# Degree counting on the tensor engine moved to 32-partition quarters of the DEG bank, with row totals counted in pairs

A Trainium2 kernel in raw Bass, reviewed for correctness before it was run.

## The reference

~~~python
import numpy as np
import jax
import jax.numpy as jnp
def _softmax(x, axis=-1):
    return jax.nn.softmax(x, axis=axis)
def _gelu(x):
    return jax.nn.gelu(x, approximate=True)
def _silu(x):
    return jax.nn.silu(x)
def _sigmoid(x):
    return jax.nn.sigmoid(x)
def _layernorm(x, axis=-1, eps=1e-05):
    m = jnp.mean(x, axis=axis, keepdims=True)
    v = jnp.var(x, axis=axis, keepdims=True)
    return (x - m) / jnp.sqrt(v + eps)
def _scatter_add(tgt, idx, src, axis=0):
    return tgt.at[idx].add(src)
def _segment_sum(src, seg, n):
    return jax.ops.segment_sum(src, seg, n)
kernel_name = 'mk_adj_preln_d4_adj_r2_ef943c'
def setup_inputs(seed: int=0):
    np.random.seed(seed)
    _w = jnp.asarray
    def _rec_inputs():
        import jax
        import jax.numpy as jnp
        _gk = jax.random.key(seed)
        x = -0.000929 + 1 * jax.random.normal(jax.random.fold_in(_gk, 1), (8192, 64), jnp.float32)
        _a = jax.random.bernoulli(jax.random.fold_in(_gk, 2), 0.000488281, (8192, 8192))
        _a = jnp.logical_or(_a, jnp.eye(8192, dtype=bool))
        _af = _a.astype(jnp.float32)
        _af = _af * jax.random.uniform(jax.random.fold_in(_gk, 3), (8192, 8192), jnp.float32, 0.05, 1)
        adj = _af
        return (x, adj)
    x, adj = _rec_inputs()
    def _L0_gnn_setup():
        import jax, jax.numpy as jnp
        import numpy as np
        P_DROP = 0.1
        key = jax.random.key(seed)
        k1, k2, k3 = jax.random.split(key, 3)
        N, D = (8192, 64)
        x = jax.random.normal(k1, (N, D), dtype=jnp.float32)
        adj = jax.random.uniform(k2, (N, N), dtype=jnp.float32)
        u = jax.random.uniform(k3, (N, D), dtype=jnp.float32)
        return {'x': x, 'adj': adj, 'u': u}
    _L0_gnn_all = _L0_gnn_setup()
    _L0_gnn_in = {k: v for k, v in _L0_gnn_all.items() if k in ('u',)}
    del _L0_gnn_all
    def _L1_gnn_setup():
        import jax, jax.numpy as jnp
        import numpy as np
        N, D_IN, D_OUT = (8192, 64, 64)
        AVG_DEG = 32.0
        L2_EPS = 1e-12
        key = jax.random.key(seed)
        kx, ka, kw, kb = jax.random.split(key, 4)
        X = jax.random.normal(kx, (N, D_IN), dtype=jnp.float32)
        adj = (jax.random.uniform(ka, (N, N)) < AVG_DEG / N).astype(jnp.float32)
        bound = 1.0 / np.sqrt(2 * D_IN)
        W = jax.random.uniform(kw, (2 * D_IN, D_OUT), dtype=jnp.float32, minval=-bound, maxval=bound)
        b = jax.random.uniform(kb, (D_OUT,), dtype=jnp.float32, minval=-bound, maxval=bound)
        return {'X': X, 'adj': adj, 'W': W, 'b': b}
    _L1_gnn_all = _L1_gnn_setup()
    _L1_gnn_in = {k: v for k, v in _L1_gnn_all.items() if k in ('W', 'b')}
    del _L1_gnn_all
    def _L2_gnn_setup():
        import jax, jax.numpy as jnp
        import numpy as np
        N = 8192
        IN_C = 64
        OUT_C = 64
        key = jax.random.key(seed)
        k1, k2, k3 = jax.random.split(key, 3)
        g_data = jax.random.normal(k1, (N, IN_C), dtype=jnp.float32)
        g_adj = jax.random.uniform(k2, (N, N), dtype=jnp.float32)
        bound = 1.44 * np.sqrt(6.0 / (IN_C + OUT_C))
        W = jax.random.uniform(k3, (IN_C, OUT_C), dtype=jnp.float32, minval=-bound, maxval=bound)
        return {'g_data': g_data, 'g_adj': g_adj, 'W': W}
    _L2_gnn_all = _L2_gnn_setup()
    _L2_gnn_in = {k: v for k, v in _L2_gnn_all.items() if k in ('W',)}
    del _L2_gnn_all
    def _L3_gnn_setup():
        import jax, jax.numpy as jnp
        import numpy as np
        N = 8192
        F = 64
        O = 64
        key = jax.random.key(seed)
        k1, k2, k3 = jax.random.split(key, 3)
        features = jax.random.normal(k1, (N, F), dtype=jnp.float32)
        adj = jax.random.uniform(k2, (N, N), dtype=jnp.float32)
        W = jax.random.normal(k3, (O, 2 * F), dtype=jnp.float32)
        return {'features': features, 'adj': adj, 'W': W}
    _L3_gnn_all = _L3_gnn_setup()
    _L3_gnn_in = {k: v for k, v in _L3_gnn_all.items() if k in ('W',)}
    del _L3_gnn_all
    return {'x': x, 'adj': adj, 'L0_gnn_u': _L0_gnn_in['u'], 'L1_gnn_W': _L1_gnn_in['W'], 'L1_gnn_b': _L1_gnn_in['b'], 'L2_gnn_W': _L2_gnn_in['W'], 'L3_gnn_W': _L3_gnn_in['W']}
def reference(x, adj, L0_gnn_u, L1_gnn_W, L1_gnn_b, L2_gnn_W, L3_gnn_W):
    import jax
    import jax.numpy as jnp
    def _L0_gnn_ref(x, adj, u):
        import jax, jax.numpy as jnp
        import numpy as np
        P_DROP = 0.1
        keep = (u >= P_DROP).astype(x.dtype)
        x_drop = x * keep / (1.0 - P_DROP)
        return jnp.matmul(adj, x_drop)
    def _L1_gnn_ref(X, adj, W, b):
        import jax, jax.numpy as jnp
        import numpy as np
        N, D_IN, D_OUT = (8192, 64, 64)
        AVG_DEG = 32.0
        L2_EPS = 1e-12
        deg = jnp.clip(jnp.sum(adj, axis=1, keepdims=True) + 1.0, 1.0, None)
        h_neigh = (adj @ X + X) / deg
        concat = jnp.concatenate([X, h_neigh], axis=1)
        z = concat @ W + b
        out = jax.nn.relu(z)
        norm = jnp.linalg.norm(out, axis=1, keepdims=True)
        return out / jnp.maximum(norm, L2_EPS)
    def _L2_gnn_ref(g_data, g_adj, W):
        import jax, jax.numpy as jnp
        import numpy as np
        N = 8192
        IN_C = 64
        OUT_C = 64
        n = g_adj.shape[0]
        a = g_adj + jnp.eye(n, dtype=g_adj.dtype)
        deg = a.sum(axis=1)
        dinv = jnp.where(deg > 0, deg ** (-0.5), 0.0)
        a_norm = dinv[:, None] * a * dinv[None, :]
        out = a_norm @ g_data
        out = out @ W
        return out
    def _L3_gnn_ref(features, adj, W):
        import jax, jax.numpy as jnp
        import numpy as np
        N = 8192
        F = 64
        O = 64
        deg = jnp.sum(adj, axis=1, keepdims=True)
        neigh = adj @ features / (deg + 1.0)
        data = jnp.concatenate([features, neigh], axis=-1)
        return data @ W.T
    h = jnp.maximum(_layernorm(x, axis=-1), 0.0)
    x = x + _L0_gnn_ref(h, adj, L0_gnn_u)
    h = jnp.maximum(_layernorm(x, axis=-1), 0.0)
    x = x + _L1_gnn_ref(h, adj, L1_gnn_W, L1_gnn_b)
    h = jnp.maximum(_layernorm(x, axis=-1), 0.0)
    x = x + _L2_gnn_ref(h, adj, L2_gnn_W)
    h = jnp.maximum(_layernorm(x, axis=-1), 0.0)
    x = x + _L3_gnn_ref(h, adj, L3_gnn_W)
    return x
_drawn_inputs = setup_inputs
def setup_inputs(seed=0):
    import zlib
    import numpy as np
    out = dict(_drawn_inputs(seed))
    spreads = {}
    factors = {'L1_gnn_b': 4.111}
    for name, (base, spread) in spreads.items():
        noise = np.random.default_rng([zlib.crc32(name.encode()), seed]).standard_normal(out[name].shape)
        drawn = base * np.exp(spread * noise) if base else spread * noise
        out[name] = jnp.asarray(drawn.astype(out[name].dtype))
    for name, factor in factors.items():
        out[name] = (out[name] * factor).astype(out[name].dtype)
    return out
~~~

## The kernel before

This version passed the check below.

Parts that the change does not touch are left out, as marked.

~~~python
from contextlib import ExitStack
import concourse.bass as bass
from concourse import mybir
N = 8192
F = 64
P = 128
TILES = N // P
ROWS = 16
LAST = ROWS - 1
TPR = TILES // ROWS
COLS = TPR * P
FEATS = TPR * F
UNIT = TPR * COLS
RING = 12
QUARTERS = 4
HEAD = 4
LAYERS = 4
P_DROP = 0.1
LN_EPS = 1e-5
L2_EPS = 1e-12
LEAST_DEGREE = 2.0 ** -100
SINGLES = [list(range(LAST, b, -1)) for b in range(ROWS)]
PE_SUMS = [SINGLES[b][1:7 - b] for b in range(6)] + [[]] * (ROWS - 6)
DVE_SUMS = [[g for g in SINGLES[b] + list(range(b)) if g not in PE_SUMS[b]] for b in range(ROWS)]
FIRST_A = (((3, 1), (1, 1)), ((3, 2), (2, 1)), ((3, 3), (2, 2)))
FIRST_C = (((0, 0), (1, 0)), ((3, 0), (2, 0)))
SECOND_D = (((1, 0), (0, 0)), ((2, 0), (3, 0)), ((1, 1), (3, 1)), ((2, 1), (3, 2)), ((2, 2), (3, 3)))
def upper(job):
    return LAST - 1 - job[0], LAST - job[1]
def lower(job):
    return job
HEAD_PLACE = {2: upper, 3: lower}
GROUPS_AFTER = {b: [] for b in range(HEAD, ROWS)}
for quad in range(3):
    pending = list(range(4 * quad + 3))
    for b in range(4 * quad + 4, 4 * quad + 8):
        share = -(-len(pending) // (4 * quad + 8 - b))
        GROUPS_AFTER[b] = [(quad, r) for r in pending[:share]]
        pending = pending[share:]
FINAL_ROWS = [0, 1, 14, 13, 12] + list(range(2, 12))
GROUPS = [qr for b in range(HEAD, ROWS) for qr in GROUPS_AFTER[b]] + [(3, r) for r in FINAL_ROWS]
def group_sources(quad, r):
    return [g for g in range(4 * quad, 4 * quad + 4) if g > r]
ORDER = (list(range(ROWS)), list(range(LAST, -1, -1)), list(range(ROWS)),
         [0, 1, 15, 14, 13, 12] + list(range(2, 12)))
def rank(layer, b):
    return layer * ROWS + ORDER[layer].index(b)
PARTS = ([(1, b) for b in range(LAST)] + [(2, b) for b in range(LAST - 1, -1, -1)] +
         [(3, b) for b in range(LAST)])
TURNS_LATE = {4: [0], 5: [1, 2], 6: [3, 4]} | {b: [b - 2] for b in range(7, ROWS)}
TURNS = ([(1, b) for b in (14, 13, 12, 11, 15, 10, 9, 8, 7, 6, 5, 4, 3, 2, 1, 0)] +
        [(3, b) for b in range(ROWS)])
BANK_UP = {13: 0, 12: 2, 11: 4, 14: 3, 10: 1}
for b in range(9, -1, -1):
    BANK_UP[b] = BANK_UP[b + 5]
BANK_DOWN = {3: 0, 1: 3, 2: 2, 0: 4} | {b: (1, 0, 2)[(b - HEAD) % 3] for b in range(HEAD, ROWS)}
LATE_GROUP = sum(len(GROUPS_AFTER[b]) for b in range(HEAD, LAST))
LATE_BANKS = (BANK_DOWN[LAST - 2], BANK_DOWN[LAST - 1], 3, 4)
# ... lines 59 to 75 left out
LOADS = loads_in_order()
RING_LOADS = [key for key in LOADS if key[0] != "diag"]
PLACE = {key: n for n, key in enumerate(RING_LOADS)}
DIAGS = {key: n for n, key in enumerate(key for key in LOADS if key[0] == "diag")}
# ... lines 80 to 86 left out
FREED = {key: n for n, key in enumerate(units_let_go())}
SUMMED = {key: n for n, key in enumerate((1, b, g) for b in range(ROWS) for g in DVE_SUMS[b])}
PROLOGUE = (3, 2, 1, 0)
ADDED = [1, 3, 2, 0] + list(range(HEAD, ROWS))
USED = [b for b in ADDED if b > 0]
def gnn_stack(nc, x_in, u_in, stream_in, w1_in, b1_in, w2_in, w3_in, x_out):
    fp32 = mybir.dt.float32
    ALU = mybir.AluOpType
    ACT = mybir.ActivationFunctionType
    X = mybir.AxisListType.X
    ctx = ExitStack()
    with ctx:
        def sbuf(name, shape):
            return ctx.enter_context(nc.sbuf_tensor(name, shape, fp32))
        def psum(name, shape):
            return ctx.enter_context(nc.psum_tensor(name, shape, fp32))
        def sem(name):
            return ctx.enter_context(nc.semaphore(name))
        x = sbuf("x", [P, TILES * F])
        states = sbuf("states", [P, TILES * 2 * F])
        h = [states[:, :].rearrange("p (t l f) -> p t l f", l=2, f=F)[:, :, i] for i in range(2)]
        ring = [sbuf(f"ring{i}", [P, UNIT]) for i in range(RING)]
        diag = [sbuf(f"diag{i}", [P, UNIT]) for i in range(2)]
        y = sbuf("y", [P, ROWS * COLS])
        u = y[:, 2 * FEATS:2 * FEATS + TILES * F]
        row_sum = sbuf("row_sum", [P, UNIT])
        row_total = [sbuf(f"row_total{i}", [P, 2 * COLS]) for i in range(2)]
        z_sb = sbuf("z_sb", [P, FEATS])
        centred = sbuf("centred", [P, FEATS])
        squares = sbuf("squares", [P, FEATS])
        scaled = [sbuf(f"scaled{i}", [P, FEATS]) for i in range(2)]
        ident = sbuf("ident", [P, P])
        picker = sbuf("picker", [P, 2 * F - 1])
        degree_rows = sbuf("degree_rows", [P, COLS])
        below = sbuf("below", [P, LAYERS, F])
        bias = sbuf("bias", [P, F])
        mean = sbuf("mean", [P, TILES // QUARTERS])
        to_root = sbuf("to_root", [P, TILES // QUARTERS])
        rooted = sbuf("rooted", [P, TILES // QUARTERS])
        inverse = sbuf("inverse", [P, TILES // QUARTERS])
        deg_to_root = sbuf("deg_to_root", [P, TILES])
        deg_rooted = sbuf("deg_rooted", [P, TILES])
        degree = sbuf("degree", [P, TILES])
        deg_clipped = sbuf("deg_clipped", [P, TILES])
        deg_clipped_inverse = sbuf("deg_clipped_inverse", [P, TILES])
        deg_inverse = sbuf("deg_inverse", [P, TILES])
        deg_rsqrt = sbuf("deg_rsqrt", [P, TILES])
        acc = [psum(f"acc{i}", [P, COLS]) for i in range(5)]
        Z = psum("Z", [P, FEATS])
        HT = psum("HT", [P, 2 * P])
        DEG = psum("DEG", [P, COLS])
        xu_loaded = [sem(f"xu_loaded{q}") for q in range(QUARTERS)]
        weights_loaded = sem("weights_loaded")
        consts_ready = sem("consts_ready")
        gp_step = sem("gp_step")
        unit_loaded = [sem(f"unit_loaded{i}") for i in range(RING)]
        diag_loaded = [sem(f"diag_loaded{i}") for i in range(2)]
        unit_freed = sem("unit_freed")
        unit_summed = sem("unit_summed")
        diag_used = sem("diag_used")
        diag_plus_one = sem("diag_plus_one")
        diag_freed = sem("diag_freed")
        diag_kept = sem("diag_kept")
        diag_restored = sem("diag_restored")
        head_done = sem("head_done")
        y_copied = sem("y_copied")
        part_copied = sem("part_copied")
        group_folded = sem("group_folded")
        last_copied = sem("last_copied")
        last_zeroed = sem("last_zeroed")
        z_done = sem("z_done")
        z_taken = sem("z_taken")
        total_ready = sem("total_ready")
        total_counted = sem("total_counted")
        deg_copied = sem("deg_copied")
        deg_turned = sem("deg_turned")
        deg_taken = sem("deg_taken")
        hT_done = sem("hT_done")
        hT_copied = sem("hT_copied")
        scaled_ready = sem("scaled_ready")
        sums_ready = sem("sums_ready")
        root_asked = sem("root_asked")
        root_done = sem("root_done")
        dve_step = sem("dve_step")
        h_ready = sem("h_ready")
        out_stored = sem("out_stored")
        block = ctx.enter_context(nc.Block())
        def own(buf, b):
            return buf[:, b * FEATS:(b + 1) * FEATS]
        def own_y(b, half=None):
            rows = slice(0, P) if half is None else slice(half * F, (half + 1) * F)
            return y[rows, b * COLS:(b + 1) * COLS]
        def half_of(bank, half):
            return acc[bank][half * F:(half + 1) * F, :]
        def by_tile(ap):
            return ap.rearrange("p (t f) -> p t f", f=F)
        def of_row(buf, b):
            return buf[:, b * TPR:(b + 1) * TPR]
        def source_tile(buf, k):
            return buf[:, k * COLS:(k + 1) * COLS]
        def slot(key):
            return ring[PLACE[key] % RING]
        def loaded(key):
            return unit_loaded[PLACE[key] % RING], 16 * (PLACE[key] // RING + 1)
# ... lines 191 to 201 left out
        def crossing(unit):
            return (unit[:, 0:3 * (COLS + P)].rearrange("p (k c) -> p k c", k=3)[:, :, 0:P],
                    unit[:, 3 * (COLS + P):UNIT])
        def kept(b):
            at = ADDED.index(b) % 4 * COLS
            return (row_sum[:, at:at + 3 * P].rearrange("p (k c) -> p k c", k=3), row_sum[:, at + 3 * P:at + COLS])
        def diag_unit(b):
            return slot((3, b, b)) if b < HEAD else diag_slot(3, b)
        def diag_unit_arrived(b):
            return loaded((3, b, b)) if b < HEAD else diag_arrived(3, b)
# ... lines 212 to 216 left out
            place = ORDER[layer].index(b) + 1
            return (sums_ready, place) if layer == 1 else (y_copied, place + layer // 2 * ROWS)
        @block.sync
        def _(sp):
            quarter = TILES * F // QUARTERS
            for q in PROLOGUE:
                part = slice(q * quarter, (q + 1) * quarter)
                sp.dma_start(x[:, part], x_in[:, part]).then_inc(xu_loaded[q], 16)
                sp.dma_start(u[:, part], u_in[:, part]).then_inc(xu_loaded[q], 16)
            for key in LOADS:
                if key[0] == "diag":
                    n = DIAGS[key]
                    if n >= 2:
                        sp.wait_ge(diag_freed, n - 1)
                    sp.dma_start(diag[n % 2][:, :], stream_in[key[2], key[2]]).then_inc(diag_loaded[n % 2], 16)
                else:
                    n = PLACE[key]
                    if n >= RING:
                        before = RING_LOADS[n - RING]
                        sp.wait_ge(*freed(before))
                        if before in SUMMED:
                            sp.wait_ge(unit_summed, SUMMED[before] + 1)
                    sp.dma_start(ring[n % RING][:, :],
                                 stream_in[key[1], key[2]]).then_inc(unit_loaded[n % RING], 16)
        @block.gpsimd
        def _(gp):
            nc.gpsimd.memset(own_y(LAST, 1), 0.0).then_inc(gp_step, 1)
            gp.wait_ge(gp_step, 1)
            nc.gpsimd.memset(ident[:, :], 0.0)
            nc.gpsimd.memset(picker[:, :], 0.0)
            nc.gpsimd.memset(below[:, 0, :], 0.0).then_inc(gp_step, 1)
            gp.wait_ge(gp_step, 2)
            nc.gpsimd.memset(picker[:, F - 1:F], 1.0)
            nc.gpsimd.affine_select(out=ident[:, :], in_=ident[:, :], compare_op=ALU.not_equal, fill=1.0,
                                    base=0, pattern=[[-1, P]], channel_multiplier=1)
            nc.gpsimd.affine_select(out=below[:, 0, :], in_=below[:, 0, :], compare_op=ALU.not_equal,
                                    fill=1.0, base=0, pattern=[[-1, F]],
                                    channel_multiplier=1).then_inc(gp_step, 1)
            gp.wait_ge(gp_step, 3)
            nc.gpsimd.affine_select(out=below[:, 0, :], in_=below[:, 0, :], compare_op=ALU.not_equal,
                                    fill=1.0, base=-F, pattern=[[-1, F]],
                                    channel_multiplier=1).then_inc(consts_ready, 1)
            gp.wait_ge(z_done, rank(1, LAST) + 1)
            nc.gpsimd.memset(own_y(LAST, 1), 0.0).then_inc(last_zeroed, 1)
        @block.scalar
        def _(act):
            act.dma_start(below[0:F, 1, :], w1_in[F:2 * F, :]).then_inc(weights_loaded, 16)
            act.dma_start(below[F:2 * F, 1, :], w1_in[0:F, :]).then_inc(weights_loaded, 16)
            act.dma_start(below[0:F, 2, :], w2_in).then_inc(weights_loaded, 16)
            act.dma_start(below[F:2 * F, 2, :], w2_in).then_inc(weights_loaded, 16)
            act.dma_start(below[0:F, 3, :], w3_in[F:2 * F, :]).then_inc(weights_loaded, 16)
            act.dma_start(below[F:2 * F, 3, :], w3_in[0:F, :]).then_inc(weights_loaded, 16)
            act.dma_start(bias[:, :], b1_in.to_broadcast([P, F])).then_inc(weights_loaded, 16)
            roots = 0
            def root(out, in_):
                nonlocal roots
                roots += 1
                act.wait_ge(root_asked, roots)
                nc.scalar.activation(out, in_, ACT.Sqrt).then_inc(root_done, 1)
            def norm_root():
                root(rooted[:, 0:TPR], to_root[:, 0:TPR])
            def degree_root():
                root(deg_rooted[:, :], deg_to_root[:, :])
            def copy_y(b, bank, half):
                nc.scalar.copy(own_y(b, 0), half_of(bank, half)).then_inc(y_copied, 1)
            def copy_y_both(b, low, high):
                nc.scalar.copy(own_y(b, 0), half_of(low, 0))
                nc.scalar.copy(own_y(b, 1), half_of(high, 1)).then_inc(y_copied, 1)
            def copy_part(layer, b, bank, half):
                nc.scalar.copy(own_y(b, 1 if layer == 2 else 0), half_of(bank, half)).then_inc(part_copied, 1)
            def copy_hT(layer, b):
                act.wait_ge(hT_done, TURNS.index((layer, b)) + 1)
                by_parity = own_y(b, 1).rearrange("p (k l n) -> p l k n", k=2, l=2)
                for parity in range(2):
                    turned = HT[parity * F:(parity + 1) * F, :].rearrange("p (k n) -> p k n", k=2)
                    done = nc.scalar.copy(by_parity[:, parity], turned)
                done.then_inc(hT_copied, 1)
            def keep_diag(b):
                act.wait_ge(*diag_unit_arrived(b))
                n = ADDED.index(b)
                if n == 0:
                    act.wait_ge(total_ready, ROWS)
                if n >= 4:
                    act.wait_ge(*restored(ADDED[n - 4]))
                (three, last), (to_three, to_last) = crossing(diag_unit(b)), kept(b)
                nc.scalar.copy(to_three, three)
                nc.scalar.copy(to_last, last).then_inc(diag_kept, 1)
            def restore_diag(b):
                if b == 0:
                    act.wait_ge(head_done, 4 + 1)
                else:
                    act.wait_ge(diag_used, ROWS + USED.index(b) + 1)
                (three, last), (to_three, to_last) = kept(b), crossing(diag_unit(b))
                nc.scalar.copy(to_three, three)
                nc.scalar.copy(to_last, last).then_inc(diag_restored, 1)
            for _ in PROLOGUE:
                root(rooted[:, :], to_root[:, :])
            for b in range(ROWS):
                if b > 0:
                    norm_root()
                if b == LAST:
                    act.wait_ge(total_counted, ROWS)
                    nc.scalar.copy(degree_rows[:, :], DEG[:, :]).then_inc(deg_copied, 1)
                    degree_root()
                    copy_hT(1, 14)
                    copy_hT(1, 13)
                if b > 0:
                    act.wait_ge(*diag_let_go(1, b - 1))
                    act.wait_ge(z_done, rank(0, b - 1) + 1)
                    copy_part(1, b - 1, (b - 1) % 2, 1)
                if b == LAST:
                    copy_hT(1, 12)
                    copy_hT(1, 11)
                if b == 0:
                    act.wait_ge(diag_used, 1)
                else:
                    act.wait_ge(*freed((1, b, b - 1)))
                if b < LAST:
                    copy_y_both(b, b % 2, 2 + b % 2)
                else:
                    copy_y(b, b % 2, 0)
            norm_root()
            act.wait_ge(*diag_let_go(1, LAST))
            nc.scalar.copy(own_y(LAST, 0), half_of(1, 0)).then_inc(last_copied, 1)
            copy_hT(1, LAST)
            for _ in range(4):
                norm_root()
            act.wait_ge(*freed((2, 14, 15)))
            copy_part(2, 14, BANK_UP[14], 1)
            norm_root()
            norm_root()
            act.wait_ge(*freed((2, 13, 14)))
# ... lines 349 to 410 left out
            act.wait_ge(out_stored, 16 * ROWS)
        @block.tensor
        def _(pe):
            def mm(bank, half, layer, J, moving, start, stop):
                return nc.tensor.matmul(half_of(bank, half), h[layer % 2][:, J], moving, start=start, stop=stop)
            def await_unit(key, *layers):
                pe.wait_ge(*loaded(key))
                for layer in layers:
                    pe.wait_ge(*state(layer, key[2]))
            def alone(key, layer, low, high, first, last_low, last_high):
                for k in (0, 2):
                    J = key[2] * TPR + k
                    mm(low, 0, layer, J, source_tile(slot(key), k), first and k == 0, last_low and k == 2)
                    done = mm(high, 1, layer, J + 1, source_tile(slot(key), k + 1),
                              first and k == 0, last_high and k == 2)
                done.then_inc(unit_freed, 1)
            def both(key, layer, bank, first, first_next, last, last_next):
                for k in range(TPR):
                    J = key[2] * TPR + k
                    mm(bank, 0, layer, J, source_tile(slot(key), k), first and k == 0, last and k == TPR - 1)
                    done = mm(bank, 1, layer + 1, J, source_tile(slot(key), k),
                              first_next and k == 0, last_next and k == TPR - 1)
                done.then_inc(unit_freed, 1)
            def both_at_once(key, bank, first, last):
                for k in range(TPR):
                    J = key[2] * TPR + k
                    done = nc.tensor.matmul(acc[bank][:, :], states[:, J * 2 * F:(J + 1) * 2 * F],
                                            source_tile(slot(key), k), start=first and k == 0,
                                            stop=last and k == TPR - 1)
                done.then_inc(unit_freed, 1)
            def finish(layer, b):
                n = rank(layer, b)
                if layer < 3:
                    pe.wait_ge(*gathered(layer, b))
                elif b == LAST:
                    pe.wait_ge(sums_ready, ROWS + 1)
                else:
                    pe.wait_ge(group_folded, GROUPS.index((3, b)) + 1)
                if layer % 2:
                    pe.wait_ge(hT_copied, TURNS.index((layer, b)) + 1)
                if layer == 2 and b == LAST:
                    pe.wait_ge(last_zeroed, 1)
                if n >= 1:
                    pe.wait_ge(z_taken, n)
                for t in range(TPR):
                    mm_z = nc.tensor.matmul(Z[:, t * F:(t + 1) * F], own_y(b)[:, t * P:(t + 1) * P], below[:, layer, :],
                                            start=True, stop=True)
                mm_z.then_inc(z_done, 1)
            def count_unit(key):
                b = key[1]
                pick = picker[:, F - 1 - b:2 * F - 1 - b]
                for k in (0, 2):
                    for half in range(2):
                        nc.tensor.matmul(DEG[half * F:(half + 1) * F, :], pick, source_tile(slot(key), k + half),
                                         start=key == (1, 0, PE_SUMS[0][0]) and k == 0, stop=False)
            def count_total(b):
                pick = picker[:, F - 1 - b:2 * F - 1 - b]
                pe.wait_ge(total_ready, b + 1)
                for half in range(2):
                    mm_d = nc.tensor.matmul(DEG[half * F:(half + 1) * F, :], pick,
                                            row_total[b % 2][:, half * COLS:(half + 1) * COLS],
                                            start=False, stop=b == LAST)
                mm_d.then_inc(total_counted, 1)
            def turn_degrees():
                pe.wait_ge(deg_copied, 1)
                for t in range(TPR):
                    mm_d = nc.tensor.matmul(HT[:, t * ROWS:(t + 1) * ROWS], degree_rows[:, t * P:(t + 1) * P],
                                            below[:, 0, 0:ROWS], start=True, stop=True)
                mm_d.then_inc(deg_turned, 1)
            def turn_own(layer, b):
                n = TURNS.index((layer, b))
                pe.wait_ge(scaled_ready, n + 1)
                if n >= 1:
                    pe.wait_ge(hT_copied, n)
                else:
                    pe.wait_ge(deg_taken, 1)
                for k in range(2):
                    columns = slice(k * P, (k + 1) * P)
                    mm_t = nc.tensor.transpose(HT[:, columns], scaled[n % 2][:, columns], ident[:, :])
                mm_t.then_inc(hT_done, 1)
            def head_first(phase, step, behind=None):
                banks = BANK_UP if phase == 2 else BANK_DOWN
                for k in range(TPR):
                    for half, job in enumerate(step):
                        b, g = HEAD_PLACE[phase](job)
                        key = (phase, b, g)
                        if k == 0:
                            await_unit(key, phase - 1)
                            if b == g:
                                pe.wait_ge(*plus_one(b))
                        done = mm(banks[b], half, phase - 1, g * TPR + k, source_tile(slot(key), k),
                                  k == 0 and job[1] == min(job[0], 1), k == TPR - 1 and job[1] == 0)
                        if k == TPR - 1 and job[1] == 0:
                            done.then_inc(head_done, 1)
                        elif k == TPR - 1 and b == g:
                            done.then_inc(diag_used, 1)
                    if k == 1 and behind is not None:
                        behind()
            def head_second(phase, step, behind=None):
                banks = BANK_UP if phase == 2 else BANK_DOWN
                for k in range(TPR):
                    for half, job in enumerate(step):
                        b, g = HEAD_PLACE[phase](job)
                        key = (phase, b, g)
                        if k == 0:
                            await_unit(key, phase)
                            if b == g:
                                pe.wait_ge(*restored(b))
                        done = mm(banks[b], half, phase, g * TPR + k, source_tile(slot(key), k),
                                  k == 0 and job[1] == 0, k == TPR - 1 and job[1] == job[0])
                        if k == TPR - 1:
                            done.then_inc(unit_freed, 1)
                    if k == 1 and behind is not None:
                        behind()
            def await_group_bank(n):
                before = group_waited_for(n)
                if before is not None:
                    pe.wait_ge(group_folded, before + 1)
                elif n < LATE_GROUP:
                    pe.wait_ge(part_copied, PARTS.index((3, 1)) + 1)
                else:
                    r = LAST - 2 + LATE_BANKS.index(group_bank(n))
                    pe.wait_ge(*gathered(2, r))
                    pe.wait_ge(part_copied, PARTS.index((3, r)) + 1)
            pe.wait_ge(consts_ready, 1)
            for b in range(ROWS):
                low, high = b % 2, 2 + b % 2
                if b >= 2:
                    pe.wait_ge(*gathered(0, b - 2))
                for i, g in enumerate(SINGLES[b]):
                    await_unit((1, b, g), 0)
                    if g in PE_SUMS[b]:
                        count_unit((1, b, g))
                    alone((1, b, g), 0, low, high, i == 0, False, b > 0 and g == b + 1)
                    if i == 0 and b > 0:
                        finish(0, b - 1)
                        count_total(b - 1)
                if b >= 2:
                    pe.wait_ge(part_copied, PARTS.index((1, b - 2)) + 1)
                for g in range(b - 1):
                    await_unit((1, b, g), 0, 1)
                    both((1, b, g), 0, low, b == LAST and g == 0, g == 0, False, False)
                    if b == LAST and g == 0:
                        finish(0, b - 1)
                        count_total(b - 1)
                    if b == LAST and g == 10:
                        count_total(LAST)
                    if b == LAST and g == 11:
                        turn_degrees()
                    if b == LAST and g in (12, 13):
                        turn_own(1, 26 - g)
                pe.wait_ge(*diag_arrived(1, b))
                if b == 0:
                    for k in (0, 2):
                        mm(low, 0, 0, k, source_tile(diag_slot(1, b), k), False, k == 2)
                        done = mm(high, 1, 0, k + 1, source_tile(diag_slot(1, b), k + 1), False, k == 2)
                    done.then_inc(diag_used, 1)
                else:
                    pe.wait_ge(diag_plus_one, b)
                    pe.wait_ge(*state(1, b - 1))
                    for k in range(TPR):
                        used = mm(low, 0, 0, b * TPR + k, source_tile(diag_slot(1, b), k), False, False)
                        done = mm((b - 1) % 2, 1, 1, (b - 1) * TPR + k, source_tile(diag_slot(1, b - 1), k),
                                  b == 1 and k == 0, k == TPR - 1)
                    used.then_inc(diag_used, 1)
                    done.then_inc(diag_freed, 1)
                    if b == LAST:
                        turn_own(1, 12)
                    await_unit((1, b, b - 1), 0, 1)
                    both((1, b, b - 1), 0, low, False, b == 1, True, False)
            turn_own(1, 11)
            pe.wait_ge(weights_loaded, 7 * 16)
            pe.wait_ge(part_copied, PARTS.index((1, 14)) + 1)
            head_first(2, FIRST_A[0], behind=lambda: finish(0, LAST))
            head_first(2, FIRST_A[1])
            head_first(2, FIRST_A[2])
            pe.wait_ge(diag_plus_one, ROWS)
            pe.wait_ge(*state(1, LAST))
            for k in (0, 1):
                J = LAST * TPR + k
                mm(1, 1, 1, J, source_tile(diag_slot(1, LAST), k), False, k == 1)
                done = mm(1, 0, 1, J + 2, source_tile(diag_slot(1, LAST), k + 2), k == 0, k == 1)
            done.then_inc(diag_freed, 1)
            turn_own(1, LAST)
# ... lines 595 to 601 left out
            for b in range(LAST - 1 - HEAD, -1, -1):
# ... lines 603 to 606 left out
                for i, g in enumerate(sources):
                    await_unit((2, b, g), 1, 2)
                    both_at_once((2, b, g), BANK_UP[b], g == LAST, g == b + 1)
                    if i == 0 and b < LAST - 1 - HEAD:
                        finish(1, b + 1)
                    if i == 2:
# ... lines 613 to 626 left out
            for b in range(HEAD, ROWS):
# ... lines 628 to 636 left out
                for i, g in enumerate(range(b - 1)):
                    await_unit((3, b, g), 2, 3)
                    both_at_once((3, b, g), bank, i == 0, False)
                    if unfinished:
                        finish(2, unfinished.pop())
                    if i < len(turns):
                        turn_own(3, turns[i])
                await_unit((3, b, b - 1), 2, 3)
                both_at_once((3, b, b - 1), bank, False, False)
                pe.wait_ge(*diag_arrived(3, b))
                pe.wait_ge(*plus_one(b))
                if b > HEAD:
                    pe.wait_ge(*restored(b - 1))
                for k in range(TPR):
                    used = mm(bank, 0, 2, b * TPR + k, source_tile(diag_slot(3, b), k), False, k == TPR - 1)
                    if b > HEAD:
                        done = mm(BANK_DOWN[b - 1], 1, 3, (b - 1) * TPR + k, source_tile(diag_slot(3, b - 1), k),
                                  False, k == TPR - 1)
                used.then_inc(diag_used, 1)
                if b > HEAD:
# ... lines 657 to 669 left out
            for place, r in enumerate(FINAL_ROWS):
                if place == 2:
# ... lines 672 to 674 left out
                    for k in (0, 1):
                        J = LAST * TPR + k
                        mm(bank, 1, 3, J, source_tile(diag_slot(3, LAST), k), False, k == 1)
                        done = mm(bank, 0, 3, J + 2, source_tile(diag_slot(3, LAST), k + 2), k == 0, k == 1)
                    done.then_inc(diag_freed, 1)
                    finish(3, ended.pop())
# ... lines 681 to 696 left out
        def _(dve):
# ... lines 698 to 783 left out
                                                     op0=ALU.max, op1=ALU.mult))
                chain(nc.vector.tensor_reduce(mean[:, 0:TPR], by_tile(squares[:, :]), X, ALU.add))
                ask_root_of(to_root[:, 0:TPR], mean[:, 0:TPR], L2_EPS ** 2)
                if meanwhile is not None:
                    meanwhile()
                dve.wait_ge(root_done, roots)
                chain(nc.vector.reciprocal(inverse[:, 0:TPR], rooted[:, 0:TPR]))
                chain(nc.vector.scalar_tensor_tensor(out=by_tile(z_sb[:, :]), in0=by_tile(z_sb[:, :]), scalar=0.0,
                                                     in1=spread(inverse[:, 0:TPR]), op0=ALU.max, op1=ALU.mult))
                chain(nc.vector.tensor_tensor(own(x, b), z_sb[:, :], own(x, b), ALU.add))
                next_states(1, b, scale=of_row(deg_rsqrt, b), meanwhile=meanwhile_again)
            def end_layer_2(b):
                scaled_z(2, b, deg_rsqrt)
                chain(nc.vector.tensor_tensor(own(x, b), z_sb[:, :], own(x, b), ALU.add))
                next_states(2, b)
            def end_layer_3(b):
                scaled_z(3, b, deg_inverse)
                nc.vector.tensor_tensor(own(x, b), z_sb[:, :], own(x, b), ALU.add).then_inc(h_ready, 1)
                dve.wait_ge(h_ready, QUARTERS + rank(3, b) + 1)
            def sum_unit(key, count):
                dve.wait_ge(*loaded(key))
                before = row_sum[:, :] if count > 1 else slot(count_first)[:, :]
                nc.vector.tensor_tensor(row_sum[:, :], before, slot(key)[:, :],
                                        ALU.add).then_inc(unit_summed, 1 if count > 1 else 2)
                dve.wait_ge(unit_summed, SUMMED[key] + 1)
            def sum_diag(b):
                dve.wait_ge(*diag_arrived(1, b))
                chain(nc.vector.tensor_tensor(row_sum[:, :], row_sum[:, :], diag_slot(1, b)[:, :], ALU.add))
            def fold(b):
                if b >= 2:
                    dve.wait_ge(total_counted, b - 1)
                nc.vector.tensor_tensor(row_total[b % 2][:, :], row_sum[:, 0:2 * COLS], row_sum[:, 2 * COLS:4 * COLS],
                                        ALU.add).then_inc(total_ready, 1)
                dve.wait_ge(total_ready, b + 1)
            def add_one(b):
                three, last = crossing(diag_slot(1, b))
                dve.wait_ge(diag_used, b + 1)
                chain(nc.vector.tensor_tensor(three, three, ident[:, :].unsqueeze(1).to_broadcast([P, 3, P]), ALU.add))
                nc.vector.tensor_tensor(last, last, ident[:, :], ALU.add).then_inc(diag_plus_one, 1)
            def add_one_again(b):
                three, last = crossing(diag_unit(b))
                dve.wait_ge(*diag_unit_arrived(b))
                dve.wait_ge(diag_kept, ADDED.index(b) + 1)
                chain(nc.vector.tensor_tensor(three, three, ident[:, :].unsqueeze(1).to_broadcast([P, 3, P]), ALU.add))
                nc.vector.tensor_tensor(last, last, ident[:, :], ALU.add).then_inc(diag_plus_one, 1)
            def degrees():
                dve.wait_ge(deg_turned, 1)
                nc.vector.tensor_scalar(degree[:, :].rearrange("p (b t) -> p t b", t=TPR),
                                        HT[:, 0:TILES].rearrange("p (t b) -> p t b", t=TPR),
                                        1.0, None, ALU.add).then_inc(deg_taken, 1)
                dve.wait_ge(deg_taken, 1)
                chain(nc.vector.tensor_scalar(deg_clipped[:, :], degree[:, :], 1.0, None, ALU.max))
                ask_root_of(deg_to_root[:, :], degree[:, :], LEAST_DEGREE)
            def degree_factors():
                chain(nc.vector.reciprocal(deg_clipped_inverse[:, :], deg_clipped[:, :]))
                chain(nc.vector.reciprocal(deg_inverse[:, :], degree[:, :]))
                dve.wait_ge(root_done, roots)
                chain(nc.vector.reciprocal(deg_rsqrt[:, :], deg_rooted[:, :]))
                chain(nc.vector.scalar_tensor_tensor(out=deg_rsqrt[:, :], in0=degree[:, :], scalar=0.0,
                                                     in1=deg_rsqrt[:, :], op0=ALU.is_gt, op1=ALU.mult))
            def scale_own(layer, b):
# ... lines 845 to 866 left out
            for b in range(ROWS):
                units = [(1, b, g) for g in DVE_SUMS[b]]
                count_first = units[0]
                for i, key in enumerate(units[1:], 1):
# ... lines 871 to 874 left out
                    sum_unit(key, i)
                    if i == 5 and b > 0:
                        end_layer_0(b - 1)
                        add_one(b - 1)
# ... lines 879 to 922 left out
def kernel(x, adj, L0_gnn_u, L1_gnn_W, L1_gnn_b, L2_gnn_W, L3_gnn_W):
# ... lines 924 to 936 left out
    arrays = {name: np.ascontiguousarray(v) for name, v in arrays.items()}
    nc = bacc.Bacc("TRN2", target_bir_lowering=False, num_devices=1, dynamic_dma_scratch_size=2048)
    args = [nc.dram_tensor(name, v.shape, mybir.dt.from_np(v.dtype), kind="ExternalInput").ap()
            for name, v in arrays.items()]
    out = nc.dram_tensor("x_out", (P, TILES * F), mybir.dt.float32, kind="ExternalOutput").ap()
# ... lines 942 to 945 left out
~~~

## The change

The degree sums use narrower picker slices, so that each matmul writes one 32-partition quarter of `DEG`. Even and odd row blocks, and the two halves of a total, get separate quarters and can occupy different column tiles of the array. Row totals are now counted two rows at a time by `count_totals`, which sends four independent matmuls back to back and increments `totals_counted` once per pair. A new constant, `chosen`, adds up the two quarters of each row while the degrees are turned.

~~~diff
--- before.py
+++ after.py
@@ -13,8 +13,9 @@
 UNIT = TPR * COLS
 RING = 12
 QUARTERS = 4
 HEAD = 4
+QUARTER = 32
 LAYERS = 4
 P_DROP = 0.1
 LN_EPS = 1e-5
 L2_EPS = 1e-12
@@ -116,8 +117,9 @@
         squares = sbuf("squares", [P, FEATS])
         scaled = [sbuf(f"scaled{i}", [P, FEATS]) for i in range(2)]
         ident = sbuf("ident", [P, P])
         picker = sbuf("picker", [P, 2 * F - 1])
+        chosen = sbuf("chosen", [P, ROWS])
         degree_rows = sbuf("degree_rows", [P, COLS])
         below = sbuf("below", [P, LAYERS, F])
         bias = sbuf("bias", [P, F])
         mean = sbuf("mean", [P, TILES // QUARTERS])
@@ -156,9 +158,9 @@
         last_zeroed = sem("last_zeroed")
         z_done = sem("z_done")
         z_taken = sem("z_taken")
         total_ready = sem("total_ready")
-        total_counted = sem("total_counted")
+        totals_counted = sem("totals_counted")
         deg_copied = sem("deg_copied")
         deg_turned = sem("deg_turned")
         deg_taken = sem("deg_taken")
         hT_done = sem("hT_done")
@@ -243,8 +245,9 @@
             nc.gpsimd.memset(own_y(LAST, 1), 0.0).then_inc(gp_step, 1)
             gp.wait_ge(gp_step, 1)
             nc.gpsimd.memset(ident[:, :], 0.0)
             nc.gpsimd.memset(picker[:, :], 0.0)
+            nc.gpsimd.memset(chosen[:, :], 0.0)
             nc.gpsimd.memset(below[:, 0, :], 0.0).then_inc(gp_step, 1)
             gp.wait_ge(gp_step, 2)
             nc.gpsimd.memset(picker[:, F - 1:F], 1.0)
             nc.gpsimd.affine_select(out=ident[:, :], in_=ident[:, :], compare_op=ALU.not_equal, fill=1.0,
@@ -252,8 +255,15 @@
             nc.gpsimd.affine_select(out=below[:, 0, :], in_=below[:, 0, :], compare_op=ALU.not_equal,
                                     fill=1.0, base=0, pattern=[[-1, F]],
                                     channel_multiplier=1).then_inc(gp_step, 1)
             gp.wait_ge(gp_step, 3)
+            for quarter in range(4):
+                own_rows = chosen[:, quarter // 2:ROWS:2]
+                last = nc.gpsimd.affine_select(out=own_rows, in_=own_rows, compare_op=ALU.not_equal, fill=1.0,
+                                               base=-QUARTER * quarter - quarter // 2, pattern=[[-2, ROWS // 2]],
+                                               channel_multiplier=1)
+                last.then_inc(gp_step, 1)
+                gp.wait_ge(gp_step, 4 + quarter)
             nc.gpsimd.affine_select(out=below[:, 0, :], in_=below[:, 0, :], compare_op=ALU.not_equal,
                                     fill=1.0, base=-F, pattern=[[-1, F]],
                                     channel_multiplier=1).then_inc(consts_ready, 1)
             gp.wait_ge(z_done, rank(1, LAST) + 1)
@@ -314,9 +324,9 @@
             for b in range(ROWS):
                 if b > 0:
                     norm_root()
                 if b == LAST:
-                    act.wait_ge(total_counted, ROWS)
+                    act.wait_ge(totals_counted, ROWS // 2)
                     nc.scalar.copy(degree_rows[:, :], DEG[:, :]).then_inc(deg_copied, 1)
                     degree_root()
                     copy_hT(1, 14)
                     copy_hT(1, 13)
@@ -455,28 +465,30 @@
                 for t in range(TPR):
                     mm_z = nc.tensor.matmul(Z[:, t * F:(t + 1) * F], own_y(b)[:, t * P:(t + 1) * P], below[:, layer, :],
                                             start=True, stop=True)
                 mm_z.then_inc(z_done, 1)
+            def pick(b):
+                return picker[:, F - 1 - b:F - 1 - b + QUARTER]
             def count_unit(key):
                 b = key[1]
-                pick = picker[:, F - 1 - b:2 * F - 1 - b]
-                for k in (0, 2):
-                    for half in range(2):
-                        nc.tensor.matmul(DEG[half * F:(half + 1) * F, :], pick, source_tile(slot(key), k + half),
-                                         start=key == (1, 0, PE_SUMS[0][0]) and k == 0, stop=False)
-            def count_total(b):
-                pick = picker[:, F - 1 - b:2 * F - 1 - b]
+                for k in range(TPR):
+                    quarter = b % 2 * 2 + k % 2
+                    nc.tensor.matmul(DEG[quarter * QUARTER:(quarter + 1) * QUARTER, :], pick(b), source_tile(slot(key), k),
+                                     start=key in ((1, 0, PE_SUMS[0][0]), (1, 1, PE_SUMS[1][0])) and k < 2, stop=False)
+            def count_totals(b):
                 pe.wait_ge(total_ready, b + 1)
                 for half in range(2):
-                    mm_d = nc.tensor.matmul(DEG[half * F:(half + 1) * F, :], pick,
-                                            row_total[b % 2][:, half * COLS:(half + 1) * COLS],
-                                            start=False, stop=b == LAST)
-                mm_d.then_inc(total_counted, 1)
+                    for r in (b - 1, b):
+                        quarter = r % 2 * 2 + half
+                        mm_d = nc.tensor.matmul(DEG[quarter * QUARTER:(quarter + 1) * QUARTER, :], pick(r),
+                                                row_total[r % 2][:, half * COLS:(half + 1) * COLS],
+                                                start=False, stop=b == LAST)
+                mm_d.then_inc(totals_counted, 1)
             def turn_degrees():
                 pe.wait_ge(deg_copied, 1)
                 for t in range(TPR):
                     mm_d = nc.tensor.matmul(HT[:, t * ROWS:(t + 1) * ROWS], degree_rows[:, t * P:(t + 1) * P],
-                                            below[:, 0, 0:ROWS], start=True, stop=True)
+                                            chosen[:, :], start=True, stop=True)
                 mm_d.then_inc(deg_turned, 1)
             def turn_own(layer, b):
                 n = TURNS.index((layer, b))
                 pe.wait_ge(scaled_ready, n + 1)
@@ -541,21 +553,21 @@
                     await_unit((1, b, g), 0)
                     if g in PE_SUMS[b]:
                         count_unit((1, b, g))
                     alone((1, b, g), 0, low, high, i == 0, False, b > 0 and g == b + 1)
+                    if i == 1 and b > 0 and b % 2 == 0:
+                        count_totals(b - 1)
                     if i == 0 and b > 0:
                         finish(0, b - 1)
-                        count_total(b - 1)
                 if b >= 2:
                     pe.wait_ge(part_copied, PARTS.index((1, b - 2)) + 1)
                 for g in range(b - 1):
                     await_unit((1, b, g), 0, 1)
                     both((1, b, g), 0, low, b == LAST and g == 0, g == 0, False, False)
                     if b == LAST and g == 0:
                         finish(0, b - 1)
-                        count_total(b - 1)
                     if b == LAST and g == 10:
-                        count_total(LAST)
+                        count_totals(LAST)
                     if b == LAST and g == 11:
                         turn_degrees()
                     if b == LAST and g in (12, 13):
                         turn_own(1, 26 - g)
@@ -810,9 +822,9 @@
                 dve.wait_ge(*diag_arrived(1, b))
                 chain(nc.vector.tensor_tensor(row_sum[:, :], row_sum[:, :], diag_slot(1, b)[:, :], ALU.add))
             def fold(b):
                 if b >= 2:
-                    dve.wait_ge(total_counted, b - 1)
+                    dve.wait_ge(totals_counted, b // 2)
                 nc.vector.tensor_tensor(row_total[b % 2][:, :], row_sum[:, 0:2 * COLS], row_sum[:, 2 * COLS:4 * COLS],
                                         ALU.add).then_inc(total_ready, 1)
                 dve.wait_ge(total_ready, b + 1)
             def add_one(b):
~~~

## The check

The check is the build for the chip, then a run in the instruction-level simulator with its race detector on. The run must end, and the outputs must be finite and agree with the reference within bounds. The ways it can end:

A. it passes
B. a data race: two accesses to the same memory (SBUF, PSUM or DRAM) that nothing orders, a PSUM bank conflict among them
C. a semaphore race: a wait that different increments can meet, or an increment or clear that is not ordered with a wait and can change what the wait sees
D. deadlock or hang: instructions wait on each other for ever, whether the build finds the cycle, the simulator stops, or the run times out
E. NaN or inf turns up in an output or on the way
F. wrong values: finite, but they differ from the reference by more than the check allows
G. a read of memory that was never written or still holds another tile's data, or an access out of bounds
H. the build refuses the kernel: no space, an operand or instruction that the hardware rules do not allow, or a check of the builder such as low-precision accumulation
I. the chip stops the program with an error

## The review, before the run

**Riskiest: how often `count_totals` runs against the waits on `totals_counted`.** The semaphore rises only in `mm_d.then_inc(totals_counted, 1)`, once per call. Two consumers wait on it:
- `act.wait_ge(totals_counted, ROWS // 2)` on the scalar engine, which needs 8.
- `dve.wait_ge(totals_counted, b // 2)` in `fold`, which needs 7 for b = 14 and b = 15.

There are two call sites. One is `count_totals(LAST)` at `b == LAST and g == 10`. The other is inside `for i, g in enumerate(SINGLES[b])`, under `if i == 1 and b > 0 and b % 2 == 0`.

`SINGLES[b]` is `list(range(LAST, b, -1))`, which has 15 − b entries. For b = 2, 4, 6, 8, 10, 12 the lengths are 13, 11, 9, 7, 5, 3, so `i == 1` is reached and rows 0 to 11 are counted. For b = 14 the list is `[15]`. The loop runs only with `i == 0`, so `count_totals(13)` is never issued.

The old code called `count_total(b - 1)` at `i == 0`, which b = 14 does reach. It also had a substitute under `b == LAST and g == 0` for the empty list of row 15. The change moves to `i == 1` and adds no substitute for row 14.

**What follows from the missing call.**
- After row 12, `totals_counted` stands at 6.
- The vector engine's `fold(14)` waits for 7, so `total_ready` stays at 14.
- The only remaining increment is in `count_totals(LAST)`, which first waits for `total_ready` to reach 16. The tensor engine stops there at the latest.
- With the vector engine stopped, `add_one(14)` and `end_layer_0(14)` do not run. The scalar engine then stops in row 15 at the latest, and the loads stop when slots are no longer released.
- Even without that cycle, seven calls could never satisfy the wait for 8.

**Other places checked.**
- `row_total` reuse: `fold(2)` and `fold(3)` wait for 1, which covers the reads of rows 0 and 1. The later pairs up to row 13 follow the same rule, so the overwrite order is sound.
- PSUM flags: `DEG` is 512 fp32 wide, one bank. By the Trainium skill's "PSUM — Partial Sum Buffer", a starting matmul clears the bank only in the quadrants it writes. Row 0 starts quarters 0 and 1, row 1 starts quarters 2 and 3, each once with `k < 2`. The first totals come in row 2, after all four starts.
- Picker: `picker[:, F - 1 - b:F - 1 - b + QUARTER]` stays within 127 columns and puts the one at output row b, with b at most 15. All 32 partitions of each quarter are written, so the scalar copy would read no unwritten PSUM.
- Output placement: quarters start at 0, 32, 64 and 96 with 32 rows. "TensorE: Matmul & The Clock Gate" of the skill allows these column tile positions.
- `chosen`: the fill lands where p = 32·quarter + quarter // 2 + 2j, in column quarter // 2 + 2j. That matches `quarter = b % 2 * 2 + half` and adds both halves of row b.
- `gp_step`: 3 before the new loop, then 4, 5, 6, 7, matching `gp.wait_ge(gp_step, 4 + quarter)`. `consts_ready` comes after these waits, so the tensor engine's read of `chosen` is ordered.
- Parity of k: with TPR = 4, `k % 2` reproduces the former `half`. Two tiles go to each quarter.
- Semaphore ownership: only the tensor engine increments `totals_counted`, in its own order, so no wait can be met by different increments.

**Least trusted place:** the guard `i == 1 and b > 0 and b % 2 == 0` at b = 14. No visible line closes this suspicion, and any added call would have appeared in the diff.

Chances: A 1%, B 1%, C 1%, D 94%, E 0%, F 1%, G 0%, H 2%, I 0%.

Forecast: D.

## The result

The version deadlocked.

~~~text
DeadlockException: Deadlock detected!
simulate(): machine quiescent with 30 timeline(s) still parked — deadlock:
  core 0 I-10277: parked on DeviceAcquire { device: Engine { engine: Pool, component: WAIT_STAGE }, role: OTHER, parts: DeviceParts { mask: 65535, mode: 0 } }
  core 0 I-1566: parked on SemWait { wait: SyncWait { sync_type: semaphore, id: 134, ant_name: Some("z_done"), wait_mode: sem_ge_imm, wait_value: Some(17), wait_reg: None }, receive_overhead_ns: 35 }
  core 0 I-1700: parked on SemWait { wait: SyncWait { sync_type: semaphore, id: 145, ant_name: Some("root_asked"), wait_mode: sem_ge_imm, wait_value: Some(19), wait_reg: None }, receive_overhead_ns: 8 }
  core 0 I-1702: parked on DeviceAcquire { device: Engine { engine: Activation, component: WAIT_STAGE }, role: OTHER, parts: DeviceParts { mask: 65535, mode: 0 } }
  core 0 I-1704: parked on DeviceAcquire { device: Engine { engine: Activation, component: WAIT_STAGE }, role: OTHER, parts: DeviceParts { mask: 65535, mode: 0 } }
  core 0 I-1706: parked on DeviceAcquire { device: Engine { engine: Activation, component: WAIT_STAGE }, role: OTHER, parts: DeviceParts { mask: 65535, mode: 0 } }
  core 0 I-1707: parked on DeviceAcquire { device: Engine { engine: Activation, component: WAIT_STAGE }, role: OTHER, parts: DeviceParts { mask: 65535, mode: 0 } }
  core 0 I-1709: parked on DeviceAcquire { device: Engine { engine: Activation, component: WAIT_STAGE }, role: OTHER, parts: DeviceParts { mask: 65535, mode: 0 } }
  core 0 I-1710: parked on DeviceAcquire { device: Engine { engine: Activation, component: WAIT_STAGE }, role: OTHER, parts: DeviceParts { mask: 65535, mode: 0 } }
  core 0 I-1712: parked on DeviceAcquire { device: Engine { engine: Activation, component: WAIT_STAGE }, role: OTHER, parts: DeviceParts { mask: 65535, mode: 0 } }
  core 0 I-4530: parked on DeviceAcquire { device: Engine { engine: PE, component: WAIT_STAGE }, role: OTHER, parts: DeviceParts { mask: 65535, mode: 0 } }
  core 0 I-4530: parked on SemWait { wait: SyncWait { sync_type: semaphore, id: 136, ant_name: Some("total_ready"), wait_mode: sem_ge_imm, wait_value: Some(16), wait_reg: None }, receive_overhead_ns: 29 }
  core 0 I-4531: parked on DeviceAcquire { device: Engine { engine: PE, component: WAIT_STAGE }, role: OTHER, parts: DeviceParts { mask: 65535, mode: 0 } }
  core 0 I-4532: parked on DeviceAcquire { device: Engine { engine: PE, component: WAIT_STAGE }, role: OTHER, parts: DeviceParts { mask: 65535, mode: 0 } }
[cut]
~~~

## The repair

A later version passed the same check. Against the failing version:

~~~diff
--- before.py
+++ after.py
@@ -251,23 +251,21 @@
             gp.wait_ge(gp_step, 2)
             nc.gpsimd.memset(picker[:, F - 1:F], 1.0)
             nc.gpsimd.affine_select(out=ident[:, :], in_=ident[:, :], compare_op=ALU.not_equal, fill=1.0,
                                     base=0, pattern=[[-1, P]], channel_multiplier=1)
             nc.gpsimd.affine_select(out=below[:, 0, :], in_=below[:, 0, :], compare_op=ALU.not_equal,
                                     fill=1.0, base=0, pattern=[[-1, F]],
                                     channel_multiplier=1).then_inc(gp_step, 1)
             gp.wait_ge(gp_step, 3)
             for quarter in range(4):
-                own_rows = chosen[:, quarter // 2:ROWS:2]
-                last = nc.gpsimd.affine_select(out=own_rows, in_=own_rows, compare_op=ALU.not_equal, fill=1.0,
-                                               base=-QUARTER * quarter - quarter // 2, pattern=[[-2, ROWS // 2]],
-                                               channel_multiplier=1)
-                last.then_inc(gp_step, 1)
+                nc.gpsimd.affine_select(out=chosen[:, :], in_=chosen[:, :], compare_op=ALU.not_equal, fill=1.0,
+                                        base=-QUARTER * quarter, pattern=[[-1, ROWS]],
+                                        channel_multiplier=1).then_inc(gp_step, 1)
                 gp.wait_ge(gp_step, 4 + quarter)
             nc.gpsimd.affine_select(out=below[:, 0, :], in_=below[:, 0, :], compare_op=ALU.not_equal,
                                     fill=1.0, base=-F, pattern=[[-1, F]],
                                     channel_multiplier=1).then_inc(consts_ready, 1)
             gp.wait_ge(z_done, rank(1, LAST) + 1)
             nc.gpsimd.memset(own_y(LAST, 1), 0.0).then_inc(last_zeroed, 1)
         @block.scalar
         def _(act):
             act.dma_start(below[0:F, 1, :], w1_in[F:2 * F, :]).then_inc(weights_loaded, 16)
@@ -463,23 +461,21 @@
                 if n >= 1:
                     pe.wait_ge(z_taken, n)
                 for t in range(TPR):
                     mm_z = nc.tensor.matmul(Z[:, t * F:(t + 1) * F], own_y(b)[:, t * P:(t + 1) * P], below[:, layer, :],
                                             start=True, stop=True)
                 mm_z.then_inc(z_done, 1)
             def pick(b):
                 return picker[:, F - 1 - b:F - 1 - b + QUARTER]
             def count_unit(key):
-                b = key[1]
                 for k in range(TPR):
-                    quarter = b % 2 * 2 + k % 2
-                    nc.tensor.matmul(DEG[quarter * QUARTER:(quarter + 1) * QUARTER, :], pick(b), source_tile(slot(key), k),
-                                     start=key in ((1, 0, PE_SUMS[0][0]), (1, 1, PE_SUMS[1][0])) and k < 2, stop=False)
+                    nc.tensor.matmul(DEG[k * QUARTER:(k + 1) * QUARTER, :], pick(key[1]), source_tile(slot(key), k),
+                                     start=key == (1, 0, PE_SUMS[0][0]), stop=False)
             def count_totals(b):
                 pe.wait_ge(total_ready, b + 1)
                 for half in range(2):
                     for r in (b - 1, b):
                         quarter = r % 2 * 2 + half
                         mm_d = nc.tensor.matmul(DEG[quarter * QUARTER:(quarter + 1) * QUARTER, :], pick(r),
                                                 row_total[r % 2][:, half * COLS:(half + 1) * COLS],
                                                 start=False, stop=b == LAST)
                 mm_d.then_inc(totals_counted, 1)
@@ -548,19 +544,19 @@
             for b in range(ROWS):
                 low, high = b % 2, 2 + b % 2
                 if b >= 2:
                     pe.wait_ge(*gathered(0, b - 2))
                 for i, g in enumerate(SINGLES[b]):
                     await_unit((1, b, g), 0)
                     if g in PE_SUMS[b]:
                         count_unit((1, b, g))
                     alone((1, b, g), 0, low, high, i == 0, False, b > 0 and g == b + 1)
-                    if i == 1 and b > 0 and b % 2 == 0:
+                    if i == min(1, LAST - 1 - b) and b > 0 and b % 2 == 0:
                         count_totals(b - 1)
                     if i == 0 and b > 0:
                         finish(0, b - 1)
                 if b >= 2:
                     pe.wait_ge(part_copied, PARTS.index((1, b - 2)) + 1)
                 for g in range(b - 1):
                     await_unit((1, b, g), 0, 1)
                     both((1, b, g), 0, low, b == LAST and g == 0, g == 0, False, False)
                     if b == LAST and g == 0:
~~~

## Which parts matter

Each of these was run through the same check:

- only the part of the repair at lines 260 to 264 (from `own_rows = chosen[:, quarter // 2:ROWS:2]`) of the failing version: deadlocked, as before
- only the part of the repair at lines 472 to 476 (from `b = key[1]`) of the failing version: deadlocked, as before
- only the part of the repair at lines 557 to 557 (from `if i == 1 and b > 0 and b % 2 == 0:`) of the failing version: passed the check

## Why

**The fault.** `count_totals` is the only place that raises `totals_counted`, by one per call. The call for the odd row before an even row stands in `for i, g in enumerate(SINGLES[b])`, under `if i == 1 and b > 0 and b % 2 == 0:`.

`SINGLES[b]` is `list(range(LAST, b, -1))`, with 15 − b entries. For b = 2, 4, 6, 8, 10 and 12 it has 13 to 3 entries, so `i == 1` occurs. For b = 14 it is `[15]`, so only `i == 0` occurs. `count_totals(13)` is therefore never issued. Six calls come from this site, and a seventh, `count_totals(LAST)`, stands at `b == LAST and g == 10`.

**The cycle, in code order.**
- Vector engine: `fold(0)` to `fold(13)` run and bring `total_ready` to 14. `fold(14)` then executes `dve.wait_ge(totals_counted, b // 2)`, which needs 7. The count is 6. Its own `total_ready` increment comes after that wait.
- Tensor engine: the next increment of `totals_counted` is at the end of `count_totals(LAST)`. That call begins with `pe.wait_ge(total_ready, b + 1)`, which needs 16. Values 15 and 16 come only from `fold(14)` and `fold(15)`.

Each engine waits for something the other places behind its own wait.

**The message.** I-4530 is the tensor engine parked on `total_ready` with wait value 16, which is `count_totals(LAST)`.

I-1700 waits for `root_asked` 19. The scalar engine issues four roots in the prologue and one per trip from b = 1, so the 19th is the `norm_root()` of trip 15. The 19th request would come from the vector engine's work on row 14, which follows `fold(14)`.

I-1566 waits for `z_done` 17, which is `rank(1, LAST) + 1`. That is `finish(1, LAST)` on the tensor engine, later than `count_totals(LAST)`. These two are victims, not members of the cycle.

Even without the cycle, the scalar engine's `act.wait_ge(totals_counted, ROWS // 2)` needs 8, and only seven calls exist.

**The repair.** The line `if i == min(1, LAST - 1 - b) and b > 0 and b % 2 == 0:` gives 1 for b up to 12 and 0 for b = 14. `count_totals(13)` is then issued after the single unit of row 14. The count is 7 for `fold(14)` and `fold(15)`, and 8 after `count_totals(LAST)`.

This part alone passed the check, values included. It is a cure: it restores the missing work as well as the missing increment. Lowering the waits would have left the totals of rows 12 and 13 out of `DEG` (not run).

The other two parts, on `chosen` and on `count_unit`, each deadlocked alone, as before. They have nothing to do with the hang. Together they give each tile index its own quarter and sum all four quarters per row. The pass with line 557 alone shows that the former two-quarter layout also met the check.

**Not settled.** The message is cut and no vector engine entry is printed. The call of `fold` is in lines left out, so its place before the row-14 root request is inferred from the scalar engine's stopping point. Whether either layout part, added to the line-557 part without the other, would give right values is not run.

## On a chip

The fault would hang a chip as well: each of the two waits needs an increment that comes only behind the other wait, whatever the timing. This rests on the code's own counts and order, and the Trainium skill's "Debugging Trainium Hangs" lists an unsatisfiable set of semaphore waits among the usual causes of a kernel hang.

## The review in hindsight

The review named the fault and the right letter. The deciding step was to work out the length of `SINGLES[b]` for every even b instead of trusting the guard: "For b = 14 the list is `[15]`. The loop runs only with `i == 0`, so `count_totals(13)` is never issued."

It then put numbers on both sides, 6 increments against a wait for 7, and 14 against 16. The tool's `total_ready` wait of 16 on the tensor engine is the stop it predicted, and the `root_asked` wait of 19 is the scalar stop "in row 15 at the latest".

Comparing with the old call at `i == 0`, and its substitute under `b == LAST and g == 0`, showed what the change had lost. Its clearing of `chosen`, the picker and the `DEG` starts is borne out by the run in which only the guard was repaired.

## What to carry to other kernels

When a call that increments a semaphore is moved to a later index of an inner loop whose length shrinks with the outer trip, evaluate the guard for every outer trip, the shortest lists first. Add up how often the call really runs and set that against every wait on the semaphore, the final one included. When several increments are merged into one per group, repeat the count for the last groups: here the penultimate group lost its only call and two engines then waited for each other.
